# A change to a kernel

A Trainium2 kernel in raw Bass for eight cores. Each change is traced through the code before it is run; then its result is given, and at the end why.

## The inputs

From the reference program:

~~~python
kernel_name = 'mk_seq_preln_d1_jaxref_r2_bf8abe'
_drawn_inputs = setup_inputs
def setup_inputs(seed: int=0):
    np.random.seed(seed)
    _w = jnp.asarray
    def _L0_attn_setup():
        import jax, jax.numpy as jnp
        import numpy as np
        import math
        B, T, E, H = (4, 1024, 512, 16)
        D = E // H
        rng = jax.random.key(seed)
        k1, k2, k3, k4, k5 = jax.random.split(rng, 5)
        scale_w = 1.0 / math.sqrt(E)
        return {'query': jax.random.normal(k1, (B, T, E), jnp.float32), 'key': jax.random.normal(k2, (B, T, E), jnp.float32), 'value': jax.random.normal(k3, (B, T, E), jnp.float32), 'in_proj_weight': jax.random.normal(k4, (3 * E, E), jnp.float32) * scale_w, 'out_proj_weight': jax.random.normal(k5, (E, E), jnp.float32) * scale_w}
    _L0_attn_in = _L0_attn_setup()
    def _L0_ffn_setup():
        import jax, jax.numpy as jnp
        import numpy as np
        from jax import lax
        T, B, I, M, O = (128, 64, 512, 512, 512)
        def _xavier(key, shape):
            fan_out, fan_in = shape
            limit = float(np.sqrt(6.0 / (fan_in + fan_out)))
            return jax.random.uniform(key, shape, jnp.float32, -limit, limit)
        key = jax.random.key(seed)
        ks = jax.random.split(key, 9)
        x = jax.random.normal(ks[0], (T, B, I), jnp.float32)
        return {'x': x, 'wf': _xavier(ks[1], (M, I)), 'uf': _xavier(ks[2], (M, M)), 'bf': jnp.zeros((M,), jnp.float32), 'wi': _xavier(ks[3], (M, I)), 'ui': _xavier(ks[4], (M, M)), 'bi': jnp.zeros((M,), jnp.float32), 'wc': _xavier(ks[5], (M, I)), 'uc': _xavier(ks[6], (M, M)), 'bc': jnp.zeros((M,), jnp.float32), 'wo': _xavier(ks[7], (O, I)), 'uo': _xavier(ks[8], (O, M)), 'bo': jnp.zeros((O,), jnp.float32), 'in_c': jnp.zeros((M,), jnp.float32)}
    _L0_ffn_in = _L0_ffn_setup()
    _d = {'L0_attn_query': _L0_attn_in['query'], 'L0_attn_key': _L0_attn_in['key'], 'L0_attn_value': _L0_attn_in['value'], 'L0_attn_in_proj_weight': _L0_attn_in['in_proj_weight'], 'L0_attn_out_proj_weight': _L0_attn_in['out_proj_weight'], 'L0_ffn_wf': _L0_ffn_in['wf'], 'L0_ffn_uf': _L0_ffn_in['uf'], 'L0_ffn_bf': _L0_ffn_in['bf'], 'L0_ffn_wi': _L0_ffn_in['wi'], 'L0_ffn_ui': _L0_ffn_in['ui'], 'L0_ffn_bi': _L0_ffn_in['bi'], 'L0_ffn_wc': _L0_ffn_in['wc'], 'L0_ffn_uc': _L0_ffn_in['uc'], 'L0_ffn_bc': _L0_ffn_in['bc'], 'L0_ffn_wo': _L0_ffn_in['wo'], 'L0_ffn_uo': _L0_ffn_in['uo'], 'L0_ffn_bo': _L0_ffn_in['bo'], 'L0_ffn_in_c': _L0_ffn_in['in_c']}
    _x0 = _d['L0_attn_query']
    _d['L0_attn_query'] = jax.random.normal(jax.random.fold_in(jax.random.key(seed), 1), (8, 1024, 512), dtype=_x0.dtype)
    del _x0
    return _d
def setup_inputs(seed=0):
    import zlib
    import numpy as np
    out = dict(_drawn_inputs(seed))
    spreads = {'L0_ffn_bf': (0.0, 0.795),
     'L0_ffn_bi': (0.0, 0.713),
     'L0_ffn_bc': (0.0, 0.1),
     'L0_ffn_bo': (0.0, 0.1),
     'L0_ffn_in_c': (0.0, 0.8)}
    factors = {}
    for name, (base, spread) in spreads.items():
        noise = np.random.default_rng([zlib.crc32(name.encode()), seed]).standard_normal(out[name].shape)
        drawn = base * np.exp(spread * noise) if base else spread * noise
        out[name] = jnp.asarray(drawn.astype(out[name].dtype))
    for name, factor in factors.items():
        out[name] = (out[name] * factor).astype(out[name].dtype)
    return out
~~~

## The kernel

This version passes the check below. Parts that the changes do not touch are left out, as marked.

~~~python
from contextlib import ExitStack
import numpy as np
import concourse.bass as bass
from concourse import mybir
ALU = mybir.AluOpType
ACT = mybir.ActivationFunctionType
AX_X = mybir.AxisListType.X
F32 = mybir.dt.float32
F16 = mybir.dt.float16
BF16 = mybir.dt.bfloat16
U32 = mybir.dt.uint32
CORES = 8
P = 128
B, T, E = 8, 1024, 512
H, D = 16, 32
NQ = T // CORES
TT = T // P
OWN = NQ // TT
EC = E // P
HG = P // D
NG = H // HG
GROUPS = B * NG
UNITS = TT
HALF = T // 2
HL = 2
PASSES = ((0, 0), (0, 1), (1, 0))
MAX_PIECES = (("early", 0), ("early", 2), ("late", 0), ("early", 1), ("early", 3), ("late", 1))
# ... lines 28 to 30 left out
VW = 2 * D + 1
GATES = 3
LN_EPS = 1e-5
EXPONENT = 0x7F800000
W_TOP = 4.0
FF_TOP = 4096.0
# ... lines 37 to 42 stand in the diff
FF_ORDER = ("wo", "wf", "wi", "uf", "ui", "wc", "uc", "uo")
FF = len(FF_ORDER)
OF_STATE = [int(name[0] == "u") for name in FF_ORDER]
PIECES = FF * EC
STACK_DMAS = 3 * HG
# ... lines 48 to 55 left out
KEYS_AT = {0: ((0, 0), (0, 1)), 1: ((1, 0),), 2: ((1, 1),)}
# ... lines 57 to 73 left out
def normalisation():
# ... lines 75 to 77 left out
    for b in range(2, B):
# ... lines 79 to 84 left out
        put(later + MOMENTS_IN_AT, "moments_in", b)
        for e, first in enumerate(chunks):
            put(start + (LOAD_FIRST_AT[e] if e < 2 else chunks[e - 2] + LOAD_AFTER), "load_chunk", b, e)
# ... lines 88 to 90 left out
def timeline():
    steps = []
    def add(*step):
        steps.append(step)
    def keys(n, half):
        for part in range(2):
            add("keys", n, half, part)
# ... lines 98 to 105 left out
    def first_tiles(half, *stages):
        for t in range(half * TT // 2, (half + 1) * TT // 2):
# ... lines 108 to 121 left out
    keys(0, 0)
# ... lines 123 to 127 left out
    add("keys_low", 0, 0)
    first_tiles(1, "first_turn", "first_copy")
    add("fill_ones", 0)
    keys(0, 1)
# ... lines 132 to 137 stand in the diff
    for pair in range(TT // 2):
        add("token_stats", 1, pair)
    add("token_moments", 1)
    add("queries_low", 0)
    add("moments_in", 1)
    add("masks")
    add("second_loads")
    keys(1, 0)
    keys(1, 1)
    add("weight_tops", 3)
    add("weight_split", 3)
    add("keys_low", 1, 0)
    add("fill_probabilities")
    for t in range(TT):
# ... lines 152 to 155 left out
        second_batch(t - TT)
        for part in range(2):
            add("values_in", 0, t, part)
        if t == TT - 1:
# ... lines 160 to 165 stand in the diff
            add("max_chunk", 0, 2 * (t - 2))
            add("max_chunk", 0, 2 * (t - 2) + 1)
    add("values_low", 0, TT - 1)
    later = normalisation()
    tops, splits, lows = list(range(PIECES)), list(range(PIECES)), []
# ... lines 171 to 181 stand in the diff
                second_batch(u)
# ... lines 183 to 195 stand in the diff
                if (g, u) == (0, 7):
# ... lines 197 to 204 stand in the diff
                add("queries_low", b + 1)
            for stage, at in TAIL.items():
                if b and (g, u) == at:
                    add(stage, b - 1)
# ... lines 209 to 214 left out
            if u == 7 and n + 1 < GROUPS:
# ... lines 216 to 228 left out
            for step in ENDING.get((GROUPS - n, u), ()):
                add(*step)
    for u in range(UNITS - LAG, UNITS):
        add("values", GROUPS - 1, u)
    add("heads_copy", GROUPS - 1)
# ... lines 234 to 267 left out
def work_uses():
    uses = {}
    for stage, *at in TIMELINE:
        if stage in ("first_turn", "queries", "max_rows", "heads_turn", "project_out", "ln2_turn", "output_x", "output_c",
                     "piece_reduce", "piece_scale") or \
                stage in ("keys", "values_in") and at[-1] == 1:
            key = (stage, *(at[:-1] if stage in ("keys", "values_in") else at))
            uses[key] = len(uses)
    return uses
USE = work_uses()
FILLED_BY = list(USE)
def build(nc, a):
    with ExitStack() as ctx:
        ctx.enter_context(nc.allow_non_contiguous_dma(reason="means and scales of 8 tokens a partition"))
        def sb(name, shape, dt):
            return ctx.enter_context(nc.sbuf_tensor(name, shape, dt))
        def sem(name):
            return ctx.enter_context(nc.semaphore(name))
        def slots(name, count=2):
            return [sem(f"{name}{s}") for s in range(count)]
        def scratch(name, shape, dt):
            return nc.dram_tensor(name, shape, dt, kind="Internal").ap()
        moments_dram = scratch("moments_dram", (B, 2, T), F32)
        x1_dram = scratch("x1_dram", (B, P, E), F32)
        x2_dram = scratch("x2_dram", (B, P, HL * EC * NQ), F16)
        ff_dram = scratch("ff_dram", (FF, P, HL, EC, E), F16)
        w_in = sb("w_in", [P, HL * EC * 3 * E], F16)
        w_o1 = sb("w_o1", [P, HL, EC, E], F16)
        xn = sb("xn", [P, 2 * HL * EC * T], F16)
        ks = sb("ks", [P, K_SLOTS * HG * T], F16)
# ... lines 298 to 304 stand in the diff
        xs = sb("xs", [P, 2 * 2 * E], F32)
        piece = sb("piece", [P, 2 * E], F32)
        piece_parts = sb("piece_parts", [P, 2, HL, E], F16)
        p32 = sb("p32", [P, 2, HG, NQ], F32)
        mask_q = sb("mask_q", [P, T], BF16)
        mask_t = sb("mask_t", [P, HG, OWN], BF16)
        ident16 = sb("ident16", [P, P], F16)
# ... lines 312 to 318 stand in the diff
        l_inv = sb("l_inv", [P, H], F32)
# ... lines 320 to 326 stand in the diff
        token_moments = sb("token_moments", [P, 2, TT], F32)
        power = sb("power", [P, TT], F32)
        stats2 = sb("stats2", [P, 6], F32)
        mean_var2 = sb("mean_var2", [P, 2], F32)
# ... lines 331 to 334 left out
        exp_scale, y_scale = sb("exp_scale", [P, 1], F32), sb("y_scale", [P, 1], F32)
# ... lines 336 to 342 left out
        gate_bias = sb("gate_bias", [P, GATES, EC], F32)
        c_start = sb("c_start", [P, EC], F32)
        w_in_v = w_in[:, :].rearrange("p (l e f) -> p l e f", l=HL, e=EC)
        xn_v = xn[:, :].rearrange("p (s l e t) -> p s l e t", s=2, l=HL, e=EC)
# ... lines 347 to 353 stand in the diff
        piece_v = piece[:, :].rearrange("p (s e) -> p s e", s=2)
        v_half = TT * H * VW
        w_raw = [v[:, v_half + i * 2 * EC * E:v_half + (i + 1) * 2 * EC * E].bitcast(F32) for i in range(2)] + \
                [ks[:, 2 * HG * T:2 * HG * T + 2 * EC * E].bitcast(F32)]
# ... lines 358 to 360 left out
        first_parts = v[:, 0:TT * HL * E].rearrange("p (t l e) -> p t l e", t=TT, l=HL)
        xt_second = v[:, v_half + 2 * EC * E:v_half + 2 * EC * E + 2 * 2 * T].bitcast(F32).rearrange("p (e t) -> p e t", e=2)
        w_parts = [w_in_v[:, :, :, E:2 * E], w_in_v[:, :, :, 0:E], w_in_v[:, :, :, 2 * E:3 * E], w_o1[:, :, :, :]]
        matrix = HL * EC * E
        w_gates = [xn[:, g * matrix:(g + 1) * matrix].rearrange("p (l e f) -> p l e f", l=HL, e=EC) for g in range(GATES)]
        u_out2 = xn[:, GATES * matrix:(GATES + 1) * matrix].rearrange("p (l e f) -> p l e f", l=HL, e=EC)
        w_out2 = moments[:, :].bitcast(F16).rearrange("p (l e f) -> p l e f", l=HL, e=EC)
        u_gates = [w_in_v[:, :, :, i * E:(i + 1) * E] for i in (0, 2, 1)]
        x2 = v[:, 0:B * HL * EC * NQ].rearrange("p (b l e q) -> p b l e q", b=B, l=HL, e=EC)
        zx_slots = [ks[:, slot * HG * T:slot * HG * T + B * E].bitcast(F32).rearrange("p (b e) -> p b e", b=B // 2)
# ... lines 371 to 377 stand in the diff
        bo_row, state = piece[:, 0:E], piece[:, E:2 * E]
        pre = xt[:, 0:2 * E].rearrange("p (s e) -> p s e", s=2)
        h_out = xt[:, 2 * E:4 * E].rearrange("p (s e) -> p s e", s=2)
        ps = ctx.enter_context(nc.psum_tensor("ps", [P, 8, E], F32))
        made, mask_loaded, masks_made, misc_loaded = sem("made"), sem("mask_loaded"), sem("masks_made"), sem("misc_loaded")
        own = sem("own")
        xs_first_loaded, xt_first_loaded = slots("xs_first_loaded", TT // 2), slots("xt_first_loaded", EC)
        first_normed, first_high, first_low, first_turned = sem("first_normed"), sem("first_high"), slots("first_low"), slots("first_turned")
        xs_loaded, stats_done, var_done, eps_added = slots("xs_loaded"), sem("stats_done"), sem("var_done"), sem("eps_added")
        moments_done, moments_stored, moments_loaded = sem("moments_done"), sem("moments_stored"), sem("moments_loaded")
        xt_loaded, centered, scaled = slots("xt_loaded"), sem("centered"), sem("scaled")
        xn_high, xn_done = sem("xn_high"), sem("xn_done")
        w_loaded, w_top, w_all, w_scaled = slots("w_loaded", 4), sem("w_top"), sem("w_all"), sem("w_scaled")
# ... lines 391 to 397 stand in the diff
        scores_ready, exp_done, p_done, values_done = sem("scores_ready"), sem("exp_done"), sem("p_done"), sem("values_done")
        heads_copied, heads_normed = sem("heads_copied"), sem("heads_normed")
        parts_high, parts_done, turned_done = sem("parts_high"), sem("parts_done"), sem("turned_done")
        own_loaded, x1_done, x1_stored = sem("own_loaded"), sem("x1_done"), sem("x1_stored")
        var2_done, eps2_added, rstd2_done, x2_normed, x2_stored = sem("var2_done"), sem("eps2_added"), sem("rstd2_done"), sem("x2_normed"), sem("x2_stored")
        piece_loaded, piece_topped = slots("piece_loaded"), sem("piece_topped")
        ff_topped, ff_rowed, ff_scaled = sem("ff_topped"), sem("ff_rowed"), sem("ff_scaled")
        piece_high, piece_done, piece_stored = sem("piece_high"), sem("piece_done"), slots("piece_stored")
        w_gates_loaded, u_gates_loaded = slots("w_gates_loaded", GATES), slots("u_gates_loaded", GATES)
        w_out_loaded, u_out_loaded = sem("w_out_loaded"), sem("u_out_loaded")
        x2_loaded, x1_loaded = slots("x2_loaded", B), sem("x1_loaded")
        bo_loaded = sem("bo_loaded")
        z_ready, gates_done, c_done, zx_done = sem("z_ready"), sem("gates_done"), sem("c_done"), sem("zx_done")
        state_done, pre_done, h_done = sem("state_done"), sem("pre_done"), sem("h_done")
        out_done, out_stored = slots("out_done"), sem("out_stored")
        def bank_of(use):
            return WORK + use % WORK_BANKS
        def work(use):
            return ps[:, bank_of(use), :]
# ... lines 417 to 426 left out
        def turned_tile(t):
            return work(USE["first_turn", t]).bitcast(F16).rearrange("p (l e t) -> p l e t", l=HL, e=EC)
# ... lines 429 to 436 left out
        def _(sp):
# ... lines 438 to 448 left out
            def load_chunk(b, e):
# ... lines 450 to 460 left out
            def first_loads():
# ... lines 462 to 470 left out
                load_chunk(1, 0)
                load_chunk(1, 1)
# ... lines 473 to 481 left out
            def second_loads():
                sp.wait_ge(w_done, 2)
                load_chunk(1, 2)
                load_chunk(1, 3)
# ... lines 486 to 495 left out
            def moments_in(b):
                sp.wait_ge(moments_stored, 16 * b)
                if b > 1:
# ... lines 499 to 507 stand in the diff
                elif n == K_SLOTS - 1:
# ... lines 509 to 516 stand in the diff
                    sp.wait_ge(scores_ready, unit_index((b - 1) * NG, 0))
                for r, l in enumerate((0, 1, 0)):
                    for h in range(HG):
                        sp.dma_start(qs[r * D:(r + 1) * D, b % 2, :, h], qstage[h * D:(h + 1) * D, l]
# ... lines 521 to 527 left out
            def piece_low(i):
                sp.wait_ge(piece_done, i + 1)
                sp.dma_start(ff_dram[i // EC, :, :, i % EC, :], piece_parts[:, i % 2]).then_inc(piece_stored[i % 2], 16)
                if PIECES + i + 2 < 2 * PIECES:
# ... lines 532 to 539 stand in the diff
            def ln2_turn(b):
                sp.wait_ge(turned_done, 2 * b + 2)
                sp.dma_start(x2_dram[b], turned[:, :, :, :].rearrange("p l e q -> p (l e q)")).then_inc(x2_stored, 16)
            def load_ff(part):
# ... lines 544 to 548 left out
                if part == 0:
                    sp.wait_ge(scaled, chunk_index(B, 0))
                    load("wo", w_out2, w_out_loaded)
                    sp.wait_ge(work_ready, USE["keys", (B - 1) * NG - 1, 1] + 1)
                    sp.wait_ge(work_ready, USE["values_in", B - 2, TT - 1] + 1)
                    load("wf", w_gates[0], w_gates_loaded[0])
                    load("wi", w_gates[1], w_gates_loaded[1])
                    sp.wait_ge(work_ready, USE["queries", B - 1] + 1)
                    load("uf", u_gates[0], u_gates_loaded[0])
                if part == 1:
                    sp.wait_ge(work_ready, USE["values_in", B - 1, TT - 1] + 1)
                    load("ui", u_gates[1], u_gates_loaded[1])
                if part == 2:
                    sp.wait_ge(work_ready, USE["keys", GROUPS - 1, 1] + 1)
# ... lines 563 to 567 left out
            def load_x2(b):
                sp.wait_ge(values_done, values_until(GROUPS - NG))
                sp.wait_ge(x2_stored, 16 * (b + 1))
                sp.dma_start(x2[:, b].rearrange("p l e q -> p (l e q)"), x2_dram[b]).then_inc(x2_loaded[b], 16)
                if b == B - 1:
                    sp.wait_ge(values_done, values_until(GROUPS))
                    sp.wait_ge(x1_stored, 16 * B)
                    sp.dma_start(x1_all, x1_dram.rearrange("b p e -> p b e")).then_inc(x1_loaded, 16)
            def output(b):
                sp.wait_ge(out_done[b % 2], b // 2 + 1)
# ... lines 578 to 584 stand in the diff
            sp.wait_ge(out_stored, 16 * B)
        @block.tensor
        def _(pe):
            def take(use):
# ... lines 589 to 593 left out
                if stage == "keys":
                    pe.wait_ge(k_done, 2 * at[0] + at[1] + 1)
# ... lines 596 to 603 left out
                if stage == "project_out":
                    pe.wait_ge(x1_done, at[0] + 1)
# ... lines 606 to 613 left out
            def weight_tops(r):
# ... lines 615 to 617 left out
                for i in range(first, last):
                    turned_top = nc.tensor.matmul(ps[0:1, PVB, (i - first) * P:(i - first + 1) * P], tops16[:, i:i + 1], identb[:, :],
# ... lines 620 to 622 left out
                nc.tensor.matmul(ps[:, PVB, SPREAD + first:SPREAD + last], ones_row[:, :], row_top[:, first:last],
                                 start=True, stop=True, skip_group_check=True).then_inc(w_all, 1)
            def piece_reduce():
                use = USE["piece_reduce",]
                take(use)
                pe.wait_ge(ff_topped, 1)
                nc.tensor.matmul(work(use)[0:1, 0:P], ff_top16[:, :], identb[:, :], start=True, stop=True).then_inc(work_ready, 1)
            def piece_scale():
                use = USE["piece_scale",]
                take(use)
                pe.wait_ge(ff_rowed, 1)
                nc.tensor.matmul(work(use)[:, 0:1], ones_row[:, :], ff_row[:, :], start=True, stop=True).then_inc(work_ready, 1)
# ... lines 635 to 642 left out
            def turn_parts(use, part):
                bank = work(use).bitcast(F16)
                for l in range(HL):
                    for e in range(EC):
                        at = (l * EC + e) * P
                        last = nc.tensor.transpose(bank[:, at:at + P], part(l, e), ident16[:, :])
# ... lines 649 to 655 left out
            def first_turn(t):
                use = USE["first_turn", t]
# ... lines 658 to 661 left out
            def queries(b):
                use = USE["queries", b]
# ... lines 664 to 666 left out
                for m in range(NG):
                    last = three_pass(work(use)[:, m * NQ:(m + 1) * NQ].rearrange("p (t q) -> p t q", t=TT),
# ... lines 669 to 672 left out
            def keys(n, half, part):
                b, m = divmod(n, NG)
                use = USE["keys", n, half]
                if part == 0:
                    take(use)
                    pe.wait_ge(w_done, 1)
                xn_until(b, 2 * part + 1, (half + 1) * TT // 2)
                last = three_pass(work(use), lambda l, e: w_in_v[:, l, e, E + m * P:E + (m + 1) * P],
                                  lambda l, e: xn_v[:, b % 2, l, e, half * HALF:(half + 1) * HALF],
                                  part == 0, part == 1, range(2 * part, 2 * part + 2))
                if part == 1:
                    last.then_inc(work_ready, 1)
            def values_in(b, t, part):
                use = USE["values_in", b, t]
                if part == 0:
                    take(use)
                    pe.wait_ge(w_done, 3)
                xn_until(b, 2 * part + 1)
                last = three_pass(work(use), lambda l, e: xn_v[:, b % 2, l, e, t * P:(t + 1) * P],
                                  lambda l, e: w_in_v[:, l, e, 2 * E:3 * E],
                                  part == 0, part == 1, range(2 * part, 2 * part + 2))
                if part == 1:
                    last.then_inc(work_ready, 1)
            def max_chunk(n, k):
                b, g = divmod(n, NG)
# ... lines 698 to 704 stand in the diff
                if part == "early":
                    nc.tensor.matmul(ps[:, MAXB + count % 2, :], qs[0:3 * D, b % 2, g, h, :],
                                     ks_v[0:3 * D, n % K_SLOTS, h, 0:HALF], start=True, stop=True).then_inc(max_ready, 1)
                    return
                for first, head in ((P // 2, h), (0, h + 2)):
                    last = nc.tensor.matmul(ps[first:first + P // 2, MAXB + count % 2, :], qs[0:3 * D, b % 2, g, head, LATE],
                                            ks_v[0:3 * D, n % K_SLOTS, head, HALF:T], start=True, stop=True,
                                            tile_position=(0, first), skip_group_check=True)
                last.then_inc(max_ready, 1)
            def max_rows(n):
                use = USE["max_rows", n]
# ... lines 716 to 719 left out
                for h in range(HG):
                    last = nc.tensor.matmul(work(use)[:, h * NQ:(h + 1) * NQ], mparts[:, h, :], ident16[:, :],
                                            start=h == 0, stop=h == HG - 1, skip_group_check=True)
                last.then_inc(work_ready, 1)
            def scores(n, u):
# ... lines 725 to 730 left out
                if n < K_SLOTS and u == 0:
# ... lines 732 to 734 left out
                bank = ps[:, SCB + count % 2, :].rearrange("p (h q) -> p h q", h=HG)
                for h in range(HG):
                    nc.tensor.matmul(bank[:, h, 0:NQ - u * OWN], ks_v[:, n % K_SLOTS, h, u * P:(u + 1) * P],
                                     qs[:, b % 2, g, h, u * OWN:NQ], start=h == 0, stop=False, skip_group_check=True)
                nc.tensor.matmul(bank[:, :, 0:OWN], identb[:, :], mask_t[:, :, :], start=False, stop=True,
                                 skip_group_check=True).then_inc(scores_ready, 1)
            def values(n, u):
# ... lines 742 to 749 left out
                bank = ps[:, PVB, 0:HG * VW].rearrange("p (h d) -> p h d", h=HG)
                for h in range(HG):
                    for l in range(HL):
                        last = nc.tensor.matmul(bank[:, h], pt_v[:, u, l, h, :], v_v[:, b % 2, u, g * HG + h, :],
                                                start=(u, h, l) == (0, 0, 0),
                                                stop=(u, h, l) == (UNITS - 1, HG - 1, HL - 1), skip_group_check=True)
# ... lines 756 to 773 left out
            def gate_x(t, m):
                if t == 0:
                    if MAXB + m < SCB:
                        pe.wait_ge(max_read, GROUPS * NMAX)
                    else:
                        pe.wait_ge(exp_done, GROUPS * UNITS)
# ... lines 780 to 805 left out
            def output_c():
# ... lines 807 to 809 left out
                for e in range(EC):
                    pe.wait_ge(c_done, EC * B + e + 1)
                    last = three_pass(work(use), lambda l, e: c_parts[:, B % 2, l, e, :], lambda l, e: u_out2[:, l, e, :],
                                      True, True, (e,))
                last.then_inc(work_ready, 1)
            run({"first_turn": first_turn, "queries": queries, "keys": keys, "values_in": values_in, "max_chunk": max_chunk,
# ... lines 816 to 820 left out
        def _(act):
            def filled(use):
                act.wait_ge(work_ready, use + 1)
            def weight_split(r):
                act.wait_ge(w_scaled, r + 1)
                for i in range(ROUNDS[r][0], min(ROUNDS[r][1], 4)):
                    if by_gpsimd(i):
                        nc.scalar.activation(w_raw[i], w_raw[i], ACT.Copy, scale=scale[:, i:i + 1]).then_inc(w_in_place, 1)
                        act.wait_ge(w_in_place, i)
                        nc.scalar.activation(w_parts[i][:, 0], w_raw[i], ACT.Copy).then_inc(w_high, 1)
                    else:
                        nc.scalar.activation(w_parts[i][:, 0], w_raw[i], ACT.Copy, scale=scale[:, i:i + 1]
                                             ).then_inc(w_high, 1)
            def masks():
                act.wait_ge(misc_loaded, 32)
                for g in range(GATES):
                    nc.scalar.activation(gate_bias[:, g], bias[:, g], ACT.Copy, scale=SIGMOID_HALF[g])
                act.wait_ge(mask_loaded, 32)
                nc.scalar.activation(mask_t[:, :, :], p32[:, 1, :, 0:OWN], ACT.Copy).then_inc(masks_made, 1)
                nc.scalar.activation(mask_q[:, :], piece[:, :], ACT.Copy).then_inc(masks_made, 1)
            def first_high_(t):
                act.wait_ge(first_normed, t + 1)
                nc.scalar.activation(first_parts[:, t, 0], xs_first[:, t], ACT.Copy).then_inc(first_high, 1)
            def first_copy(t):
                if t % 2:
                    return
                filled(USE["first_turn", t])
                nc.scalar.activation(xn_v[:, 0, :, :, t * P:(t + 1) * P], turned_tile(t), ACT.Copy).then_inc(first_turned[0], 1)
            def chunk_high(b, e):
                k = chunk_index(b, e)
                act.wait_ge(scaled, k + 1)
                if b >= 2 and e == 0:
                    act.wait_ge(work_ready, USE["keys", (b - 1) * NG - 1, 1] + 1)
                nc.scalar.activation(xn_v[:, b % 2, 0, e], chunk_at(b, e), ACT.Copy).then_inc(xn_high, 1)
            def queries(b):
                filled(USE["queries", b])
                if b:
                    act.wait_ge(q_stacked, 16 * STACK_DMAS * b)
                nc.scalar.activation(qstage[:, 0], work(USE["queries", b]).rearrange("p (m q) -> p m q", m=NG),
                                     ACT.Copy).then_inc(q_high, 1)
            def keys(n, half, part):
                if part == 0:
# ... lines 863 to 871 stand in the diff
                    return
                use = USE["values_in", b, t]
                filled(use)
                if b >= 2 and t == 0:
# ... lines 876 to 878 left out
                nc.scalar.activation(v_v[:, b % 2, t, :, 0:D], work(use).rearrange("p (h d) -> p h d", h=H), ACT.Copy
                                     ).then_inc(v_high, 1)
            def max_rows(n):
                b, g = divmod(n, NG)
                use = USE["max_rows", n]
                filled(use)
                nc.scalar.activation(qs[3 * D:P, b % 2, g], work(use)[3 * D:P, :].rearrange("p (h q) -> p h q", h=HG),
                                     ACT.Copy).then_inc(max_in, 1)
            def scores(n, u):
                count = unit_index(n, u)
                columns = NQ - u * OWN
                bank = ps[:, SCB + count % 2, :].rearrange("p (h q) -> p h q", h=HG)[:, :, 0:columns]
# ... lines 891 to 896 left out
                nc.scalar.activation(pt_v[:, u, 0, :, u * OWN:NQ], bank, ACT.Exp, scale=exp_scale[:, 0:1])
                if count >= 2:
                    act.wait_ge(p_done, count - 1)
                nc.scalar.activation(p32[:, count % 2, :, 0:columns], bank, ACT.Exp, scale=exp_scale[:, 0:1]
                                     ).then_inc(exp_done, 1)
            def heads_copy(n):
# ... lines 903 to 906 left out
                nc.scalar.activation(o_raw[:, g * HG:(g + 1) * HG],
                                     ps[:, PVB, 0:HG * VW].rearrange("p (h d) -> p h d", h=HG), ACT.Copy
                                     ).then_inc(heads_copied, 1)
            def split(count):
                if count > 1:
                    act.wait_ge(turned_done, count - 1)
                nc.scalar.activation(parts[:, 0], normed[:, :], ACT.Copy).then_inc(parts_high, 1)
# ... lines 914 to 916 left out
            def ln2_high(b):
                act.wait_ge(x2_normed, b + 1)
                split(2 * b + 2)
            def turn(use):
                filled(use)
                nc.scalar.activation(turned[:, :, :, :].rearrange("p l e q -> p (l e q)"), work(use).bitcast(F16), ACT.Copy
# ... lines 923 to 927 left out
            def ln2_turn(b):
                act.wait_ge(x1_done, b + 1)
# ... lines 930 to 948 left out
            def output_x_copy(b):
                use = USE["output_x", b]
                filled(use)
                if b % (B // 2) == 0:
                    act.wait_ge(scores_ready, unit_index(GROUPS - 2 + b // (B // 2), 0))
                nc.scalar.activation(zx[b], work(use), ACT.Copy).then_inc(zx_done, 1)
# ... lines 955 to 965 left out
        def _(pool):
# ... lines 967 to 980 left out
            def shift_rows(slot):
# ... lines 982 to 986 left out
                nc.gpsimd.memset(ks_v[3 * D:P, slot], SHIFT_ROW).then_inc(made, 1)
# ... lines 988 to 991 left out
            def fill_ones(b):
                if b == 0:
                    pool.wait_ge(work_ready, USE["first_turn", TT - 1] + 1)
# ... lines 995 to 997 left out
                nc.gpsimd.memset(v_v[:, b, :, :, 2 * D:VW], 1.0).then_inc(made, 1)
            def first_moments(half):
                some = slice(half * TT // 2, (half + 1) * TT // 2)
                pool.wait_ge(var_done, half + 1)
                pool.wait_ge(made, MADE_FIRST)
                nc.gpsimd.tensor_tensor(var_eps[:, some], token_moments[:, 1, some], eps[:, some], ALU.add).then_inc(eps_added, 1)
                pool.wait_ge(eps_added, half + 1)
# ... lines 1005 to 1056 left out
        def _(dve):
# ... lines 1058 to 1083 left out
            def first_moments(half):
                dve.wait_ge(stats_done, (half + 1) * TT // 2)
                moments_of(half * TT // 2, (half + 1) * TT // 2)
            def first_normalise(t):
                dve.wait_ge(moments_done, t // (TT // 2) + 1)
                nc.vector.tensor_scalar(xs_first[:, t], xs_first[:, t], token_moments[:, 0, t:t + 1], token_moments[:, 1, t:t + 1],
                                        ALU.subtract, ALU.mult).then_inc(first_normed, 1)
# ... lines 1091 to 1098 left out
            def weight_tops(r):
# ... lines 1100 to 1111 left out
                nc.vector.tensor_reduce(row_top[:, first:last], ps[0:1, PVB, 0:(last - first) * P].rearrange("o (i p) -> o i p", p=P),
                                        AX_X, ALU.max).then_inc(w_row, 1)
            def weight_split(r):
# ... lines 1115 to 1117 left out
                spread = ps[:, PVB, SPREAD:SPREAD + 5]
                after(nc.vector.tensor_scalar(inv[:, some], spread[:, some], 1.0 / W_TOP, None, ALU.mult))
# ... lines 1120 to 1124 left out
                if r == 1:
                    after(nc.vector.scalar_tensor_tensor(exp_scale[:, :], inv[:, 0:1], D ** -0.5, inv[:, 1:2],
                                                         ALU.mult, ALU.mult))
                if last == 5:
                    after(nc.vector.tensor_tensor(y_scale[:, :], inv[:, 2:3], inv[:, 3:4], ALU.mult))
            def weight_low(i):
# ... lines 1131 to 1133 left out
                nc.vector.scalar_tensor_tensor(w_parts[i][:, 1], w_raw[i], scale[:, i:i + 1], w_parts[i][:, 0],
                                               ALU.mult, ALU.subtract).then_inc(w_done, 1)
# ... lines 1136 to 1141 left out
            def scale_chunk(b, e):
# ... lines 1143 to 1146 left out
                nc.vector.tensor_tensor(chunk_at(b, e), chunk_at(b, e), moments_v[:, 1], ALU.mult).then_inc(scaled, 1)
# ... lines 1148 to 1154 left out
            def queries_low(b):
                dve.wait_ge(q_high, b + 1)
                nc.vector.tensor_tensor(qstage[:, 1], work(USE["queries", b]).rearrange("p (m q) -> p m q", m=NG),
                                        qstage[:, 0], ALU.subtract).then_inc(q_done, 1)
# ... lines 1159 to 1165 stand in the diff
                nc.vector.tensor_tensor(v_v[:, b % 2, t, :, D:2 * D],
                                        work(USE["values_in", b, t]).rearrange("p (h d) -> p h d", h=H),
                                        v_v[:, b % 2, t, :, 0:D], ALU.subtract).then_inc(v_done, 1)
            def max_chunk(n, k):
                part, h = MAX_PIECES[k]
                half = int(part == "late")
                count = n * NMAX + k
# ... lines 1173 to 1181 stand in the diff
                dve.wait_ge(max_read, (n + 1) * NMAX)
                after(nc.vector.tensor_copy(mx[LATE, 1, 2:4], mx[0:P // 2, 1, 0:2]))
                after(nc.vector.tensor_tensor(mx[LATE, 0], mx[LATE, 0], mx[LATE, 1], ALU.max))
                if n:
                    dve.wait_ge(work_ready, USE["max_rows", n - 1] + 1)
                else:
                    dve.wait_ge(made, MADE_FIRST)
                after(nc.vector.tensor_scalar(mparts[:, :, 3 * D], mx[:, 0], -1.0 / SHIFT_ROW, None, ALU.mult))
                nc.vector.scalar_tensor_tensor(mparts[:, :, 3 * D + 1], mx[:, 0], -1.0 / SHIFT_ROW, mparts[:, :, 3 * D],
                                               ALU.mult, ALU.subtract).then_inc(max_split, 1)
            def heads_norm(b):
# ... lines 1193 to 1196 left out
                after(nc.vector.reciprocal(l_inv[:, :], o_raw[:, :, 2 * D]))
                after(nc.vector.tensor_tensor(by_head, o_raw[:, :, 0:D], o_raw[:, :, D:2 * D], ALU.add))
                nc.vector.tensor_tensor(by_head, by_head, l_inv[:, :].unsqueeze(2).broadcast_to([P, H, D]), ALU.mult
# ... lines 1200 to 1204 left out
                split(2 * b + 1)
            def ln2_low(b):
                split(2 * b + 2)
            def add_own(b):
# ... lines 1209 to 1218 stand in the diff
                after(nc.vector.bn_stats(stats2[:, :], x1[:, :]))
                nc.vector.bn_aggr(mean_var2[:, :], stats2[:, :]).then_inc(var2_done, 1)
            def ln2_apply(b):
                dve.wait_ge(rstd2_done, b + 1)
                dve.wait_ge(parts_done, 2 * b + 1)
                nc.vector.tensor_scalar(normed[:, :], x1[:, :], mean_var2[:, 0:1], rstd2[:, 0:1], ALU.subtract, ALU.mult
                                        ).then_inc(x2_normed, 1)
# ... lines 1226 to 1231 left out
            def piece_reduce():
                dve.wait_ge(piece_topped, PIECES)
                after(nc.vector.tensor_scalar(piece_tops[:, 1], piece_tops[:, 1], inv[:, 4:5], None, ALU.mult))
# ... lines 1235 to 1237 left out
                use = USE["piece_reduce",]
                filled(use)
                nc.vector.tensor_reduce(ff_row[:, :], work(use)[0:1, 0:P], AX_X, ALU.max).then_inc(ff_rowed, 1)
            def piece_scale():
                use = USE["piece_scale",]
                filled(use)
                after(nc.vector.tensor_scalar(ff_inv[:, :], work(use)[:, 0:1], 1.0 / FF_TOP, None, ALU.mult))
                for g in range(GATES):
                    after(nc.vector.tensor_scalar(gate_scale[:, g:g + 1], ff_inv[:, :], SIGMOID_HALF[g], None, ALU.mult))
                after(nc.vector.reciprocal(ff_scale[:, 0:1], ff_inv[:, :]))
                nc.vector.tensor_tensor(ff_scale[:, 1:2], ff_scale[:, 0:1], inv[:, 4:5], ALU.mult).then_inc(ff_scaled, 1)
                dve.wait_ge(ff_scaled, 1)
            def piece_low(i):
# ... lines 1251 to 1253 left out
                nc.vector.scalar_tensor_tensor(piece_parts[:, i % 2, 1], piece_v[:, k % 2], ff_scale[:, which:which + 1],
                                               piece_parts[:, i % 2, 0], ALU.mult, ALU.subtract).then_inc(piece_done, 1)
            def state_parts(m, slot):
                after(nc.vector.tensor_scalar(c_parts[:, slot, 0, m], c[:, m], scale[:, 4:5], None, ALU.mult))
# ... lines 1258 to 1264 stand in the diff
            def gate_c(t, m):
                count = t * EC + m
                dve.wait_ge(gates_done, count + 1)
                forget, take_in, cell = (gates[:, count % 2, g] for g in range(GATES))
                after(nc.vector.scalar_tensor_tensor(fc, forget, 1.0, c[:, m], ALU.add, ALU.mult))
                after(nc.vector.scalar_tensor_tensor(ig, take_in, 1.0, cell, ALU.add, ALU.mult))
                after(nc.vector.tensor_tensor(total, fc, ig, ALU.add))
                after(nc.vector.tensor_scalar(c[:, m], total, 0.5, None, ALU.mult))
                state_parts(m, (t + 1) % 2)
            def output_c():
                use = USE["output_c",]
                filled(use)
                dve.wait_ge(bo_loaded, 16)
                nc.vector.scalar_tensor_tensor(state, work(use), ff_inv[:, 0:1], bo_row, ALU.mult, ALU.add
# ... lines 1279 to 1284 left out
            def output(b):
# ... lines 1286 to 1288 left out
                nc.vector.scalar_tensor_tensor(pre[:, b % 2], zx[b], ff_inv[:, 0:1], state, ALU.mult, ALU.add
# ... lines 1290 to 1294 left out
            run({"first_moments": first_moments, "first_normalise": first_normalise, "first_low": first_low_,
                 "first_copy": first_copy, "token_stats": token_stats, "token_moments": token_moments_,
                 "weight_tops": weight_tops, "weight_split": weight_split, "weight_low": weight_low, "center": center,
                 "scale": scale_chunk, "remainder": remainder, "queries_low": queries_low, "keys_low": keys_low,
# ... lines 1299 to 1303 left out
def masks(core):
# ... lines 1305 to 1309 left out
    mask_q[:, HALF:] = mask_q[late, HALF:]
    mask_t = np.where(tile[:, None] > own[None, :], MASKED, 0.0).astype(np.float32)
    return order, mask_q, np.repeat(mask_t[:, None, :], HG, axis=1)
def kernel(L0_attn_query, L0_attn_key, L0_attn_value, L0_attn_in_proj_weight, L0_attn_out_proj_weight, L0_ffn_wf,
# ... lines 1314 to 1318 left out
    w_q, w_k, w_v = np.asarray(L0_attn_in_proj_weight).reshape(3, E, E)
# ... lines 1320 to 1348 left out
~~~

## The check

Each version is built for the chip and then run in the instruction-level simulator with its race detector on. The run must end, and the outputs must be finite and agree with the reference within bounds. A version can fail by a data race, a semaphore race, a deadlock, NaN or inf, wrong values, a read of memory that it has not written, or a refusal by the build. The simulator fills memory that was never written with NaN and refuses most reads of bytes that still belong to an earlier tile. The race detector takes semaphore waits and drains, with what follows from them, as order. Queue order serves between TensorE's matmuls and transposes, except in the row-tile case below; on another engine it does not order a compute instruction's write after an earlier compute instruction's read, whatever the distance. It also counts as data races, when nothing orders them, two engines on one PSUM bank and 32-partition quadrant, reads included; two matmuls from different row tiles of one tiling mode into one bank and quadrant; and two Pool instructions in which different Q7 cores both read or both write the same 16 partitions, the cores being counted from each operand's start partition. A wait on an engine's compute instruction covers its earlier compute instructions. Most reads of SBUF or PSUM bytes last written under another tensor's name are refused, padding included.

## Change 1, to the kernel above

~~~diff
--- before.py
+++ after.py
@@ -37,6 +37,7 @@
 SHIFT_ROW = 32768.0
 MASKED = -3.0e38
 K_SLOTS = 3
+K_AHEAD = 3
 LAG = 3
 WORK, MAXB, SCB, PVB = 0, 3, 5, 7
 WORK_BANKS = MAXB - WORK
@@ -132,6 +133,7 @@
     add("weight_tops", 2)
     add("weight_split", 2)
     add("keys_low", 0, 1)
+    add("keys_stack", 0)
     add("queries", 0)
     add("weight_low", 2)
     add("shift_rows", 2)
@@ -160,6 +162,11 @@
             add("max_rows", 0)
         if t == 0:
             add("keys_low", 1, 1)
+            add("keys_stack", 1)
+        if t in (4, 6):
+            keys(2, t // 2 - 2)
+        if t in (5, 7):
+            add("keys_low", 2, t // 2 - 2)
         if t == 3:
             add("weight_low", 3)
         if 2 <= t <= 4:
@@ -171,11 +178,13 @@
     for n in range(GROUPS):
         b, g = divmod(n, NG)
         for u in range(UNITS):
-            if u or n + 2 >= GROUPS:
+            if u or n + K_AHEAD >= GROUPS:
                 add("scores", n, u)
             else:
-                add("keys", n + 2, *KEYS_AT[0][0])
+                add("keys", n + K_AHEAD, *KEYS_AT[0][0])
                 add("scores", n, u)
+            if u == 0 and n + 2 < GROUPS:
+                add("keys_stack", n + 2)
             if u == 6 and n + 1 < GROUPS:
                 add("max_parts", n + 1)
             if n == 0:
@@ -183,13 +192,11 @@
             for step in later.get(unit_index(n, u), ()):
                 add(*step)
             maxima = [("max_chunk", n + 1, k) for k in MAX_AT.get(u, ())] if n + 1 < GROUPS else []
-            if (n, u) == (GROUPS - 3, 3):
-                add("keys_low", GROUPS - 1, 1)
             for step in maxima[:1]:
                 add(*step)
-            if n + 2 < GROUPS:
+            if n + K_AHEAD < GROUPS:
                 for half, part in KEYS_AT.get(u, ())[0 if u else 1:]:
-                    add("keys", n + 2, half, part)
+                    add("keys", n + K_AHEAD, half, part)
             if b + 1 < B:
                 for k, part in VALUES_AT.get(u, ()):
                     add("values_in", b + 1, 2 * g + k, part)
@@ -197,8 +204,8 @@
                     add("queries", b + 1)
             for step in maxima[1:]:
                 add(*step)
-            if u in (1, 3) and n + 2 < GROUPS and (n, u) != (GROUPS - 3, 3):
-                add("keys_low", n + 2, u // 2)
+            if u in (1, 3) and n + K_AHEAD < GROUPS:
+                add("keys_low", n + K_AHEAD, u // 2)
             if u in (5, 7) and b + 1 < B:
                 add("values_low", b + 1, 2 * g + u // 6)
             if (g, u) == (1, 0) and b + 1 < B:
@@ -298,7 +305,7 @@
         qs = sb("qs", [P, 2, NG, HG, NQ], F16)
         v = sb("v", [P, 2 * TT * H * VW], F16)
         pt = sb("pt", [P, TT * HL * HG * NQ], F16)
-        kstage = sb("kstage", [P, HL * T], F16)
+        kstage = sb("kstage", [P, 2 * HL * T], F16)
         qstage = sb("qstage", [P, HL, NG, NQ], F16)
         xt = sb("xt", [P, 2 * T], F32)
         moments = sb("moments", [P, 2 * T], F32)
@@ -312,7 +319,6 @@
         identb = sb("identb", [P, P], BF16)
         ones_row = sb("ones_row", [1, P], BF16)
         warm = sb("warm", [P, 1], F32)
-        unmaxed = sb("unmaxed", [P, 2, HALF], BF16)
         mx = sb("mx", [P, 2, HG], F32)
         mparts = sb("mparts", [P, HG, P], F16)
         o_raw = sb("o_raw", [P, H, VW], F32)
@@ -320,7 +326,6 @@
         normed = sb("normed", [P, E], F32)
         parts = sb("parts", [P, HL, E], F16)
         turned = sb("turned", [P, HL, EC, NQ], F16)
-        x_own = sb("x_own", [P, E], F32)
         x1 = sb("x1", [P, E], F32)
         stats = sb("stats", [P, TT, 6], F32)
         eps, var_eps = sb("eps", [P, TT], F32), sb("var_eps", [P, TT], F32)
@@ -347,7 +352,7 @@
         ks_v = ks[:, :].rearrange("p (s h t) -> p s h t", s=K_SLOTS, h=HG)
         v_v = v[:, :].rearrange("p (s t h d) -> p s t h d", s=2, t=TT, h=H)
         pt_v = pt[:, :].rearrange("p (t l h q) -> p t l h q", t=TT, l=HL, h=HG)
-        kstage_v = kstage[:, :].rearrange("p (l t) -> p l t", l=HL)
+        kstage_v = kstage[:, :].rearrange("p (s l t) -> p s l t", s=2, l=HL)
         xt_v = xt[:, :].rearrange("p (s t) -> p s t", s=2)
         moments_v = moments[:, :].rearrange("p (r t) -> p r t", r=2)
         xs_v = xs[:, :].rearrange("p (s k e) -> p s k e", s=2, k=2)
@@ -371,7 +376,7 @@
                     for slot in ((GROUPS - 3) % K_SLOTS, (GROUPS - 2) % K_SLOTS)]
         zx = [zx_slots[b // (B // 2)][:, b % (B // 2)] for b in range(B)]
         x1_all = pt[:, 0:2 * B * E].bitcast(F32).rearrange("p (b e) -> p b e", b=B)
-        c_parts = kstage[:, :].rearrange("p (s l e q) -> p s l e q", s=2, l=HL, e=EC)
+        c_parts = kstage[:, 0:HL * T].rearrange("p (s l e q) -> p s l e q", s=2, l=HL, e=EC)
         gates = xs[:, 0:2 * GATES * NQ].rearrange("p (s g q) -> p s g q", s=2, g=GATES)
         fc, ig, total = (xs[:, (2 * GATES + i) * NQ:(2 * GATES + i + 1) * NQ] for i in range(3))
         c = xs[:, (2 * GATES + 3) * NQ:(2 * GATES + 3 + EC) * NQ].rearrange("p (e q) -> p e q", e=EC)
@@ -391,7 +396,7 @@
         w_turned, w_row = sem("w_turned"), sem("w_row")
         w_in_place, w_high, w_done = sem("w_in_place"), sem("w_high"), sem("w_done")
         work_ready = sem("work_ready")
-        k_high, k_done, k_stacked = sem("k_high"), sem("k_done"), sem("k_stacked")
+        k_high, k_done, k_stacked = sem("k_high"), sem("k_done"), slots("k_stacked")
         q_high, q_done, q_stacked = sem("q_high"), sem("q_done"), sem("q_stacked")
         v_high, v_done = sem("v_high"), sem("v_done")
         max_ready, max_read, max_split, max_in = sem("max_ready"), sem("max_read"), sem("max_split"), sem("max_in")
@@ -499,9 +504,7 @@
                     sp.wait_ge(scaled, chunk_index(b, 0))
                 sp.dma_start(moments_v[:, :, :].rearrange("p r t -> p (r t)"),
                              moments_dram[b].rearrange("r t -> (r t)").partition_broadcast(P)).then_inc(moments_loaded, 16)
-            def keys_low(n, half):
-                if half == 0:
-                    return
+            def keys_stack(n):
                 sp.wait_ge(k_done, 2 * n + 2)
                 if n >= K_SLOTS:
                     sp.wait_ge(scores_ready, unit_index(n - K_SLOTS + 1, 0))
@@ -509,8 +512,8 @@
                     sp.wait_ge(w_done, 3)
                 for h in range(HG):
                     for r, l in enumerate((0, 0, 1)):
-                        sp.dma_start(ks_v[r * D:(r + 1) * D, n % K_SLOTS, h], kstage_v[h * D:(h + 1) * D, l]
-                                     ).then_inc(k_stacked, 16)
+                        sp.dma_start(ks_v[r * D:(r + 1) * D, n % K_SLOTS, h], kstage_v[h * D:(h + 1) * D, n % 2, l]
+                                     ).then_inc(k_stacked[n % 2], 16)
             def queries_low(b):
                 sp.wait_ge(q_done, b + 1)
                 if b >= 2:
@@ -532,8 +535,9 @@
                     load_piece(PIECES + i + 2)
             def heads_norm(b):
                 if b:
-                    sp.wait_ge(x1_done, b)
-                sp.dma_start(x_own[:, :], a["x_own"][b]).then_inc(own_loaded, 16)
+                    sp.wait_ge(x1_stored, 16 * b)
+                    sp.wait_ge(x2_normed, b)
+                sp.dma_start(x1[:, :], a["x_own"][b]).then_inc(own_loaded, 16)
             def add_own(b):
                 sp.wait_ge(x1_done, b + 1)
                 sp.dma_start(x1_dram[b], x1[:, :]).then_inc(x1_stored, 16)
@@ -578,7 +582,7 @@
                 sp.dma_start(a["out"][b], x1_all[:, b]).then_inc(out_stored, 16)
             run({"first_loads": first_loads, "first_low": first_low_, "weight_low": weight_low,
                  "second_loads": second_loads, "token_stats": token_stats, "token_moments": moments_out,
-                 "moments_in": moments_in, "load_chunk": load_chunk, "keys_low": keys_low,
+                 "moments_in": moments_in, "load_chunk": load_chunk, "keys_stack": keys_stack,
                  "queries_low": queries_low, "masks": masks, "piece_top": piece_top, "piece_low": piece_low,
                  "heads_norm": heads_norm, "add_own": add_own,
                  "ln2_turn": ln2_turn, "load_ff": load_ff, "load_x2": load_x2, "output": output})
@@ -698,7 +702,7 @@
                 part, h = MAX_PIECES[k]
                 count = n * NMAX + k
                 if k == 0:
-                    pe.wait_ge(k_stacked, 16 * STACK_DMAS * (n + 1))
+                    pe.wait_ge(k_stacked[n % 2], 16 * STACK_DMAS * (n // 2 + 1))
                     pe.wait_ge(q_stacked, 16 * STACK_DMAS * (b + 1))
                 if count >= 2:
                     pe.wait_ge(max_read, count - 1)
@@ -863,9 +867,9 @@
                     return
                 use = USE["keys", n, half]
                 filled(use)
-                if n and half == 0:
-                    act.wait_ge(k_stacked, 16 * STACK_DMAS * n)
-                nc.scalar.activation(kstage_v[:, 0, half * HALF:(half + 1) * HALF], work(use), ACT.Copy
+                if n >= 2 and half == 0:
+                    act.wait_ge(k_stacked[n % 2], 16 * STACK_DMAS * (n // 2))
+                nc.scalar.activation(kstage_v[:, n % 2, 0, half * HALF:(half + 1) * HALF], work(use), ACT.Copy
                                      ).then_inc(k_high, 1)
             def values_in(b, t, part):
                 if part == 0:
@@ -1159,7 +1163,7 @@
             def keys_low(n, half):
                 cols = slice(half * HALF, (half + 1) * HALF)
                 dve.wait_ge(k_high, 2 * n + half + 1)
-                nc.vector.tensor_tensor(kstage_v[:, 1, cols], work(USE["keys", n, half]), kstage_v[:, 0, cols],
+                nc.vector.tensor_tensor(kstage_v[:, n % 2, 1, cols], work(USE["keys", n, half]), kstage_v[:, n % 2, 0, cols],
                                         ALU.subtract).then_inc(k_done, 1)
             def values_low(b, t):
                 dve.wait_ge(v_high, b * TT + t + 1)
@@ -1173,9 +1177,8 @@
                 if count == 0:
                     dve.wait_ge(masks_made, 2)
                 dve.wait_ge(max_ready, count + 1)
-                if count >= 2:
-                    dve.wait_ge(max_read, count - 1)
-                nc.vector.tensor_tensor_reduce(unmaxed[:, count % 2], ps[:, MAXB + count % 2, :],
+                bank = ps[:, MAXB + count % 2, :]
+                nc.vector.tensor_tensor_reduce(bank, bank,
                                                mask_q[:, half * HALF:(half + 1) * HALF], 1.0, MASKED, ALU.add, ALU.max,
                                                mx[:, half, h:h + 1]).then_inc(max_read, 1)
             def max_parts(n):
@@ -1209,10 +1212,7 @@
                 use = USE["project_out", b]
                 filled(use)
                 dve.wait_ge(own_loaded, 16 * (b + 1))
-                if b:
-                    dve.wait_ge(x1_stored, 16 * b)
-                    dve.wait_ge(x2_normed, b)
-                nc.vector.scalar_tensor_tensor(x1[:, :], work(use), y_scale[:, 0:1], x_own[:, :], ALU.mult, ALU.add
+                nc.vector.scalar_tensor_tensor(x1[:, :], work(use), y_scale[:, 0:1], x1[:, :], ALU.mult, ALU.add
                                                ).then_inc(x1_done, 1)
             def ln2_stats(b):
                 dve.wait_ge(x1_done, b + 1)
@@ -1258,7 +1258,8 @@
                 nc.vector.scalar_tensor_tensor(c_parts[:, slot, 1, m], c[:, m], scale[:, 4:5], c_parts[:, slot, 0, m],
                                                ALU.mult, ALU.subtract).then_inc(c_done, 1)
             def state_start():
-                dve.wait_ge(k_stacked, 16 * STACK_DMAS * GROUPS)
+                for s in range(2):
+                    dve.wait_ge(k_stacked[s], 16 * STACK_DMAS * GROUPS // 2)
                 for m in range(EC):
                     after(nc.vector.tensor_copy(c[:, m], c_start[:, m:m + 1].broadcast_to([P, NQ])))
                     state_parts(m, 0)
~~~

### Trace

**Step 1. The hunks in order.**
- `K_AHEAD = 3` is added.
- Prelude: `keys_stack` 0 and 1 follow `keys_low(0,1)` and `keys_low(1,1)`. `keys(2,0)` is at t=4, its low at t=5, `keys(2,1)` at t=6, its low at t=7.
- Main loop: `keys(n+3)` replaces `keys(n+2)`, and `keys_stack(n+2)` follows `scores(n,0)`. The special low at (29,3) goes.
- `kstage` doubles; `unmaxed` and `x_own` go. `kstage_v` gains a slot; `c_parts` takes slot 0.
- `k_stacked` becomes two semaphores by n%2, in SP, PE, ACT and `state_start`.
- SP `heads_norm` loads `x_own[b]` into `x1`, with new waits.
- DVE `max_chunk` writes its output back into the PSUM bank, and its wait on `max_read` goes.
- DVE `add_own` works in place on `x1`, and two waits go.

**Step 2. Space.** `kstage` grows by 2·1024·2 = 4096 B a partition. `unmaxed` frees 2·512·2 = 2048 B and `x_own` frees 512·4 = 2048 B. The net change is 0.

**Step 3. Is each group's work emitted once?** The prelude gives keys 0, 1, 2. At n=0 the loop gives `keys(3,0,0)` before `scores(0,0)`, then part 1 at u=0, and half 1 at u=1 and u=2. At n=28 it gives keys 31, with lows at u=1 and u=3. At n=29 the test `n + K_AHEAD >= GROUPS` selects scores only. Stacks 2 to 31 come at n=0 to 29. Every low follows its key, and lows stay in order of n, so `k_done = 2n+half+1` still counts properly.

**Step 4. Can ACT overwrite a `kstage` slot still being read?** With 12 DMAs, one stack adds 192.
- n=1 writes slot 1, fresh.
- n=2 waits for `k_stacked[0] >= 192*1`, which is stack 0.
- n=3 waits for `k_stacked[1] >= 192`, stack 1.
- n=17 waits for 192·8 on [1]. Stacks 1,3,…,15 number 8.
- n=31 waits for 192·15, stacks 1 to 29.

Half 1 follows half 0 on ACT behind that wait. DVE's low write waits for `k_high`, so it inherits the order. DVE's own read of the earlier high part ended before `k_done`, for which the stack waited.

**Step 5. Can stack n+2 meet a wait meant for stack n?** Stack n+2 is issued after `k_done >= 2(n+2)+2`. That needs ACT's copy of keys n+2, which waited for the full count of stack n. So PE's `16 * STACK_DMAS * (n // 2 + 1)` is reached by stack n alone. Stacks n and n+1 may be in flight together and now use different semaphores. No semaphore race follows.

**Step 6. `ks` slots.** Stack 3 at (1,0) overwrites slot 0 after `scores_ready >= unit_index(1,0)`, 8 if units are counted eight a group, so all scores of group 0 are done. `max_chunk(0,·)` is earlier on PE and is covered. Stack 31 waits on group 28's scores in the same way. Stack 2 is now at (0,0), earlier than (0,3). It meets `w_raw[2]` in slot 2 and waits for `w_done` 3. `shift_rows` writes only rows 96 to 127, while the stacks write 0 to 95.

**Step 7. Deadlock among work banks.** There are three banks. Around the prelude the uses run V3, V4, K(2,0), V5, V6, K(2,1), V7, max_rows, K(3,0).
- V6 reuses V4's bank's position three back only after V4's turn; listed exactly, it is V5 that reuses V3's bank, and V6 that reuses V4's.
- K(2,1) reuses K(2,0)'s bank, whose low is at t=5, before t=6.
- K(3,0) reuses K(2,1)'s bank, whose low is at t=7.

None of these lows waits on the later PE step. ACT's K(2,0) needs stack 0, which SP placed far earlier. Exact positions of `values_low` are left out, but it needs only its own values product and ACT's copy.

**Step 8. Deadlock through SP.** `keys_stack(n+2)` at (n,0) needs lows from (n-1,3) and scores of group n-1, all earlier in the list. ACT's `keys(n+3)` at (n,0) needs stack n+1, issued at (n-1,0). `max_chunk(n+1,0)` in group n needs the same stack. No cycle appears.

**Step 9. Is xn of the next batch ready at the earlier time?** Keys 4(b+1) are now at group 4b+1 rather than 4b+2. But `values_in(b+1, 2*g+k)` with g=0 is in group 4b and needs all four chunks. PE has therefore already waited for them. When the slot is freed, `chunk_high` waits for `USE["keys", (b-1)*NG-1, 1]`. That key is now at group 4(b-2)+4, u=2, still after the values and queries of its batch, which are issued during the preceding batch. The wait still covers every reader. `load_ff` part 0 (keys 27 at n=24) and part 2 (keys 31 at n=28, after values of batch 7) hold as well.

**Step 10. The tail.** `zx` uses slots 29%3=2 and 30%3=0. The copies wait for the scores of groups 29 and 30, and the last stack writes 31%3=1. `c_parts` needs 2·2·4·128 = 2048 elements, exactly `HL*T`. `state_start` waits for 16·12·32//2 = 3072 on each semaphore: 16 stacks each, and both parities are complete.

**Step 11. Is the in-place maximum legal and ordered?** The output is fp32 in PSUM, 512 columns, one bank. Only one tensor input lies in PSUM, the mask being SBUF. The Trainium skill's PSUM page allows VectorE 4-byte writes and one PSUM tensor input. Each element is written where it was read. The next matmul has `start=True`, which overwrites whatever the engine left; that page says VectorE writes do not touch the bits. For the late pair, both halves have `start=True` on disjoint quadrants, so neither accumulates onto masked scores.

The removed wait guarded DVE's write at count against count-2. PE's matmul for count waits for `max_read >= count-1`, and DVE waits for its `max_ready`, so the order returns through PE. `mx` against reads in `max_parts` was never covered by the removed wait: at count=6n it reached only count-2. That order goes through `max_rows`, whose PE lines are partly left out and unchanged. `gate_x` waits for all `max_read` before using banks 3 and 4.

**Step 12. `x1` as load target.** For b=1 SP waits for `x1_stored >= 16` (store done) and `x2_normed >= 1` (the last DVE read; `bn_stats` precedes it through the `var2_done` chain). Then the DMA writes, and DVE waits for `own_loaded >= 32`. Both removed DVE waits come through this path. For b=7 the counts are 112 and 7. At b=0 nothing precedes. The in-place operation has its other tensor in PSUM. SP's `add_own(b-1)` and DVE's `ln2_apply(b-1)` should precede `heads_norm(b)`, a tail stage one batch later; the `TAIL` table is left out.

**Step 13. Correction to step 7 and leftovers.** The first bullet there reduces to: V5 reuses V3's bank, V6 reuses V4's, V7 reuses V5's and max_rows V6's. All four are released by `values_low`. The dropped special at (29,3) moves keys 31 to (28,3), the ordinary pattern that earlier groups follow with more bank uses. Whether hidden lines still name `unmaxed` or `x_own` cannot be read.

**Step 14. Weighing.** No fault was found. The riskiest new access is the DMA into `x1`, closed by `sp.wait_ge(x2_normed, b)` with `sp.wait_ge(x1_stored, 16 * b)`. Next is the double `kstage`, closed by ACT's wait on `k_stacked[n % 2]`. The forecast is a pass, with remaining risk in the hidden schedule tables.

Verdict before the run: it passes the check (chance of passing: 84 in 100).

### Result

The version passed the check. It also gave the right result on a Trainium2 chip.

## Why change 1 passed

A near version failed with a semaphore race:

~~~text
SemaphoreRace: PE (I-1583) waits for semaphore $148 k_stacked >= 384, which can be met by SP (I-118) (incremented it to 208), SP (I-119) (incremented it to 224), SP (I-120) (incremented it to 240), SP (I-121) (incremented it to 256), SP (I-122) (incremented it to 272), SP (I-123) (incremented it to 288), SP (I-124) (incremented it to 304), SP (I-125) (incremented it to 320), SP (I-126) (incremented it to 336), SP (I-127) (incremented it to 352), SP (I-128) (incremented it to 368), SP (I-129) (incremented it to 384) and also by SP (I-120) (incremented it to 240), SP (I-121) (incremented it to 256), SP (I-122) (incremented it to 272), SP (I-123) (incremented it to 288), SP (I-124) (incremented [cut]
~~~

From that version to this one:

~~~diff
--- before.py
+++ after.py
@@ -397,5 +397,5 @@
         w_in_place, w_high, w_done = sem("w_in_place"), sem("w_high"), sem("w_done")
         work_ready = sem("work_ready")
-        k_high, k_done, k_stacked = sem("k_high"), sem("k_done"), sem("k_stacked")
+        k_high, k_done, k_stacked = sem("k_high"), sem("k_done"), slots("k_stacked")
         q_high, q_done, q_stacked = sem("q_high"), sem("q_done"), sem("q_stacked")
         v_high, v_done = sem("v_high"), sem("v_done")
@@ -514,5 +514,5 @@
                     for r, l in enumerate((0, 0, 1)):
                         sp.dma_start(ks_v[r * D:(r + 1) * D, n % K_SLOTS, h], kstage_v[h * D:(h + 1) * D, n % 2, l]
-                                     ).then_inc(k_stacked, 16)
+                                     ).then_inc(k_stacked[n % 2], 16)
             def queries_low(b):
                 sp.wait_ge(q_done, b + 1)
@@ -703,5 +703,5 @@
                 count = n * NMAX + k
                 if k == 0:
-                    pe.wait_ge(k_stacked, 16 * STACK_DMAS * (n + 1))
+                    pe.wait_ge(k_stacked[n % 2], 16 * STACK_DMAS * (n // 2 + 1))
                     pe.wait_ge(q_stacked, 16 * STACK_DMAS * (b + 1))
                 if count >= 2:
@@ -869,5 +869,5 @@
                 filled(use)
                 if n >= 2 and half == 0:
-                    act.wait_ge(k_stacked, 16 * STACK_DMAS * (n - 1))
+                    act.wait_ge(k_stacked[n % 2], 16 * STACK_DMAS * (n // 2))
                 nc.scalar.activation(kstage_v[:, n % 2, 0, half * HALF:(half + 1) * HALF], work(use), ACT.Copy
                                      ).then_inc(k_high, 1)
@@ -1259,5 +1259,6 @@
                                                ALU.mult, ALU.subtract).then_inc(c_done, 1)
             def state_start():
-                dve.wait_ge(k_stacked, 16 * STACK_DMAS * GROUPS)
+                for s in range(2):
+                    dve.wait_ge(k_stacked[s], 16 * STACK_DMAS * GROUPS // 2)
                 for m in range(EC):
                     after(nc.vector.tensor_copy(c[:, m], c_start[:, m:m + 1].broadcast_to([P, NQ])))
~~~

Doubling `kstage` makes the count on `k_stacked` fragile. ACT may refill slot n%2 once stack n-2 has landed, so stack n+1 can be issued while stack n is in flight.

In the near version all stacks raised one `k_stacked`. PE's wait for 384 was meant for stack 1's twelve DMAs (208 to 384, I-118 to I-129). ACT's keys 2 had waited only for `16 * STACK_DMAS * (n - 1)` = 192. The message says other increments can also meet 384; its list is cut, so stack 2's DMAs making up the count are likely rather than named.

Now the semaphore is chosen by `n % 2`. Stack n+2 is issued only after `k_done >= 2 * n + 6`. That follows ACT's copy of keys n+2, which waited for `16 * STACK_DMAS * (n // 2 + 1)` on the same semaphore, the full count of stack n. So the increments up to stack n's target are that parity's stacks up to n alone. The deciding rule comes from the message: a wait must not be reachable by different sets of increments. The Trainium skill's DMA page gives the hazard: two DMAs in flight on one semaphore let a wait pass before the first has landed.

The trace in hindsight. Step 5 decided it: stack n+2 cannot be issued before stack n's full count, and neighbouring stacks use different semaphores. Step 9 is false in one number: "That key is now at group 4(b-2)+4". Key (b-1)*NG-1 = 4b-5 is issued at n = 4b-8, that is group 4(b-2); for b = 2 it is keys 3 at group 0. The conclusion holds, since values and queries of batch b-2 are issued before that group. Step 11 on `mx`, step 12 on `TAIL`, and steps 7 and 13 on the exact turn order rested on left-out lines. The pass settles these, and that no hidden line needs the removed tensors, for the checker; the chip run only showed the right result.

To carry over. When a staging buffer is doubled so that two groups of DMAs can be in flight, check that each wait's target cannot be made up partly by the next group's increments. One semaphore per slot suffices here because refilling a slot waits for that slot's full count.
